# A change to a kernel

A Trainium2 kernel in raw Bass. Each change is traced through the code before it is run; then its result is given, and at the end why.

## The inputs

The reference program's inputs, by name, type and shape:

~~~text
x: float32 [1, 64, 256, 256]
L0_conv_pair: float32 [1, 256, 256, 128]
L0_conv_Wq: float32 [256, 256]
L0_conv_bq: float32 [256]
L0_conv_Wk: float32 [256, 256]
L0_conv_bk: float32 [256]
L0_conv_Wv: float32 [256, 256]
L0_conv_bv: float32 [256]
L0_conv_Wpb: float32 [128, 8]
L0_conv_bpb: float32 [8]
L0_conv_Wo: float32 [256, 256]
L0_conv_bo: float32 [256]
L0_conv_gamma: float32 [256]
L0_conv_beta: float32 [256]
L1_conv_z: float32 [1, 256, 33]
L1_conv_Xw1: float32 [33, 64]
L1_conv_Xb1: float32 [64]
L1_conv_Xw2: float32 [64, 64]
L1_conv_Xb2: float32 [64]
L1_conv_Xw3: float32 [64, 64]
L1_conv_Xb3: float32 [64]
L1_conv_Xwo: float32 [64, 64]
L1_conv_Xfreq: float32 [1, 64]
L1_conv_Yw1: float32 [33, 64]
L1_conv_Yb1: float32 [64]
L1_conv_Yw2: float32 [64, 64]
L1_conv_Yb2: float32 [64]
L1_conv_Yw3: float32 [64, 64]
L1_conv_Yb3: float32 [64]
L1_conv_Ywo: float32 [64, 64]
L1_conv_Yfreq: float32 [1, 64]
L1_conv_bias: float32 [64]
L2_conv_z: float32 [1, 256, 33]
L2_conv_Xw1: float32 [33, 64]
L2_conv_Xb1: float32 [64]
L2_conv_Xw2: float32 [64, 64]
L2_conv_Xb2: float32 [64]
L2_conv_Xw3: float32 [64, 64]
L2_conv_Xb3: float32 [64]
L2_conv_Xwo: float32 [64, 64]
L2_conv_Xfreq: float32 [1, 64]
L2_conv_Yw1: float32 [33, 64]
L2_conv_Yb1: float32 [64]
L2_conv_Yw2: float32 [64, 64]
L2_conv_Yb2: float32 [64]
L2_conv_Yw3: float32 [64, 64]
L2_conv_Yb3: float32 [64]
L2_conv_Ywo: float32 [64, 64]
L2_conv_Yfreq: float32 [1, 64]
L2_conv_bias: float32 [64]
L3_conv_z: float32 [1, 256, 33]
L3_conv_Xw1: float32 [33, 64]
L3_conv_Xb1: float32 [64]
L3_conv_Xw2: float32 [64, 64]
L3_conv_Xb2: float32 [64]
L3_conv_Xw3: float32 [64, 64]
L3_conv_Xb3: float32 [64]
L3_conv_Xwo: float32 [64, 64]
L3_conv_Xfreq: float32 [1, 64]
L3_conv_Yw1: float32 [33, 64]
L3_conv_Yb1: float32 [64]
L3_conv_Yw2: float32 [64, 64]
L3_conv_Yb2: float32 [64]
L3_conv_Yw3: float32 [64, 64]
L3_conv_Yb3: float32 [64]
L3_conv_Ywo: float32 [64, 64]
L3_conv_Yfreq: float32 [1, 64]
L3_conv_bias: float32 [64]
~~~

## The kernel

This version passes the check below.

~~~python
import math
from contextlib import ExitStack
import concourse.bass as bass
from concourse import mybir
import numpy as np
L = 256
D = 256
P = 128
B = L // P
H = 8
HD = D // H
Q = H // 4
C_PAIR = 128
LAYERS = 3
HALF = 64
PAD = L + P
LN_EPS = 1e-5
ROUND = 1.5 * 2.0 ** 23
TWO_PI = (6.28125, 0.0019350051879882812, 3.019916e-07)
PI_BELOW = 3.1415925
PAIR_ROWS = 16
def build(nc, x, xT, pairT, w, wpb, bpb, bcol, brow, zT, w1, w2, fbias, decay, ident, cbias, out):
    fp32 = mybir.dt.float32
    f32r = mybir.dt.float32r
    ALU = mybir.AluOpType
    ACT = mybir.ActivationFunctionType
    N = x.shape[0]
    SCALE = 1.0 / math.sqrt(HD)
    filters_dram = nc.dram_tensor("filters_dram", (LAYERS, P, PAD), fp32, kind="Internal").ap()
    pb_dram = nc.dram_tensor("pb_dram", (H, L, L), fp32, kind="Internal").ap()
    with ExitStack() as ctx:
        def sb(name, shape, dtype=fp32):
            return ctx.enter_context(nc.sbuf_tensor(name, shape, dtype))
        def bank(name):
            return ctx.enter_context(nc.psum_tensor(name, [P, 512], fp32))
        def sem(name):
            return ctx.enter_context(nc.semaphore(name))
        W = sb("W", [P, 4, B, D])
        WS = sb("WS", [P, 4, 2, B, D], f32r)
        wpb_sb = sb("wpb_sb", [P, 32])
        bpb_sb = sb("bpb_sb", [P, 1])
        bcol_sb = sb("bcol_sb", [P, 3, Q])
        bq_scaled = sb("bq_scaled", [P, Q])
        brow_sb = sb("brow_sb", [P, 3, D])
        ident_sb = sb("ident_sb", [P, P])
        cbias_sb = sb("cbias_sb", [P, LAYERS, N])
        minus_half = sb("minus_half", [P, B])
        zT_sb = sb("zT_sb", [P, LAYERS, L])
        w1_sb = sb("w1_sb", [P, LAYERS, HALF])
        w2_sb = sb("w2_sb", [P, 3, LAYERS, HALF])
        fbias_sb = sb("fbias_sb", [P, LAYERS, 4])
        decay_sb = sb("decay_sb", [P, L])
        arg = sb("arg", [P, LAYERS, L])
        turns = sb("turns", [P, LAYERS, L])
        hid = sb("hid", [P, LAYERS, L])
        taps = sb("taps", [P, LAYERS, PAD])
        pair_sb = [sb(f"pair_sb{u}", [P, PAIR_ROWS * L]) for u in range(2)]
        pb_stage = [sb(f"pb_stage{u}", [P, 2, 512]) for u in range(2)]
        PB = sb("PB", [P, H, B, L])
        XT = sb("XT", [P, B, L])
        XR = sb("XR", [P, B, D])
        XTS = sb("XTS", [P, 2, B, L], f32r)
        QK = sb("QK", [P, 2, Q, L])
        QKS = sb("QKS", [P, 4, Q, L], f32r)
        STACK = sb("STACK", [P, 4, 2, Q, L], f32r)
        V = sb("V", [P, B, D])
        PR = sb("PR", [P, H, B, L])
        PT = sb("PT", [P, H, B, L])
        neg_max = sb("neg_max", [P, H, B])
        row_sum = sb("row_sum", [P, H, B])
        inv_sum = sb("inv_sum", [P, H, B])
        AO = sb("AO", [P, 2, Q, L], f32r)
        Y = sb("Y", [P, B, D])
        stats = sb("stats", [P, B, 6])
        mean_var = sb("mean_var", [P, B, 2])
        var_eps = sb("var_eps", [P, B])
        rstd = sb("rstd", [P, B])
        X1 = sb("X1", [P, B, D])
        X = sb("X", [P, B, D])
        U = sb("U", [P, L])
        US = sb("US", [P, 2, L], f32r)
        OUT = sb("OUT", [P, B, D])
        TP = sb("TP", [P, LAYERS, 2, L])
        TYS = sb("TYS", [P, LAYERS, 2, L], f32r)
        S_bank = [bank("S_bank0"), bank("S_bank1")]
        T_bank = [bank("T_bank0"), bank("T_bank1")]
        A_bank = [bank("A_bank0"), bank("A_bank1")]
        C_bank = [bank("C_bank0"), bank("C_bank1")]
        PAIR_BANKS = (T_bank, (A_bank[1], C_bank[1]))
        const_loaded = sem("const_loaded")
        filt_loaded = sem("filt_loaded")
        wpb_loaded = sem("wpb_loaded")
        const_made = sem("const_made")
        ws_ready = sem("ws_ready")
        bq_ready = sem("bq_ready")
        filt_mm = sem("filt_mm")
        filt_step = sem("filt_step")
        filt_sin = sem("filt_sin")
        filt_stored = sem("filt_stored")
        pair_loaded = [sem("pair_loaded0"), sem("pair_loaded1")]
        pb_mm = sem("pb_mm")
        pb_copied = sem("pb_copied")
        pb_stored = [sem("pb_stored0"), sem("pb_stored1")]
        pb_loaded = sem("pb_loaded")
        xt_loaded = sem("xt_loaded")
        xr_loaded = sem("xr_loaded")
        toep_loaded = [sem(f"toep_loaded{l}") for l in range(LAYERS)]
        out_stored = sem("out_stored")
        q_done, q_ready = sem("q_done"), sem("q_ready")
        k_done, k_ready = sem("k_done"), sem("k_ready")
        v_done, v_ready = sem("v_done"), sem("v_ready")
        xts_ready = sem("xts_ready")
        qks_step = sem("qks_step")
        stack_loaded = [sem(f"stack_loaded{c}") for c in range(4)]
        s_done = sem("s_done")
        max_done = sem("max_done")
        exp_done = sem("exp_done")
        inv_done = sem("inv_done")
        norm_done = sem("norm_done")
        t_done = sem("t_done")
        pt_even, pt_odd = sem("pt_even"), sem("pt_odd")
        av_done = sem("av_done")
        ao_high, ao_low = sem("ao_high"), sem("ao_low")
        wo_done = sem("wo_done")
        xr_biased = sem("xr_biased")
        res_done = sem("res_done")
        ln_step = sem("ln_step")
        rstd_ready = sem("rstd_ready")
        x1_ready = sem("x1_ready")
        c_done = sem("c_done")
        u_ready, u_low = sem("u_ready"), sem("u_low")
        tys_step = [sem(f"tys_step{l}") for l in range(LAYERS)]
        x_ready = sem("x_ready")
        dve_idle, pool_idle = sem("dve_idle"), sem("pool_idle")
        def exists(channel):
            return not isinstance(channel, int) or 0 <= channel < N
        def over_channels(eng, step):
            for n in range(3):
                step(n)
            with eng.Fori(3, N - 2) as n:
                step(n)
            for n in range(N - 2, N + 2):
                step(n)
        def wait(eng, s, value):
            if not (isinstance(value, int) and value <= 0):
                eng.wait_ge(s, value)
        def wait_apart(eng, s, value, idle):
            if not (isinstance(value, int) and value <= 0):
                eng.wait_ge(s, value)
                eng.sem_inc(idle, 1)
        def toeplitz_product(psum, lhs, tile, signal):
            for m in range(B):
                cols = slice(m * L, (m + 1) * L)
                nc.tensor.matmul(psum[:, cols], lhs[:, 0, m * P:(m + 1) * P], tile[:, ::-1],
                                 start=True, stop=False)
                last = nc.tensor.matmul(psum[:, m * L + P:(m + 1) * L], lhs[:, 1, m * P:(m + 1) * P],
                                        tile[:, :P - 1:-1], start=False, stop=True)
            last.then_inc(signal, 1)
        def split_toeplitz_product(psum, layer, low_ready, signal):
            def wide(m, up, tp, start=False, stop=False):
                return nc.tensor.matmul(psum[:, m * L:(m + 1) * L], US[:, up, m * P:(m + 1) * P],
                                        TYS[:, layer, tp, ::-1], start=start, stop=stop)
            for m in range(B):
                wide(m, 0, 0, start=True)
                wide(m, 0, 1)
                nc.tensor.matmul(psum[:, m * L + P:(m + 1) * L], U[:, m * P:(m + 1) * P],
                                 TP[:, layer, 1, :P - 1:-1], start=False, stop=False)
                if m == 0:
                    nc.tensor.wait_ge(u_low, low_ready)
                last = wide(m, 1, 0, stop=True)
            last.then_inc(signal, 1)
        PARTS = ((1, 0), (0, 1), (0, 0))
        def project_T(psum, which, signal):
            for m in range(Q):
                for i, (wp, xp) in enumerate(PARTS):
                    for k in range(B):
                        last = nc.tensor.matmul(psum[:, m * L:(m + 1) * L], WS[:, which, wp, k, m * P:(m + 1) * P],
                                                XTS[:, xp, k, :], start=(i + k == 0),
                                                stop=(i + k == len(PARTS) + B - 2))
            last.then_inc(signal, 1)
        def stack(eng, k, c):
            wait(eng, s_done, 8 * (k - 1) + (2 * c + 2))
            eng.wait_ge(qks_step, 4 * k + 4)
            for g, parts in enumerate((slice(0, 3, 2), slice(1, 3, 1), slice(0, 4, 3), slice(1, 4, 2))):
                eng.dma_start(STACK[32 * g:32 * g + 32, c, :, :, :].bitcast(fp32),
                              QKS[32 * c:32 * c + 32, parts, :, :].bitcast(fp32)).then_inc(stack_loaded[c], 16)
        def load_toeplitz(eng, n, layer):
            src = bass.AP(tensor=filters_dram.tensor, offset=filters_dram.offset + n * PAD + layer * P * PAD,
                          ap=[[1, P], [HALF * PAD, 2], [1, L]])
            eng.dma_start(TP[:, layer, :, :], src).then_inc(toep_loaded[layer], 16)
        block = ctx.enter_context(nc.Block())
        @block.sync
        def _(sp):
            def load_pair(u, chunk):
                sp.dma_start(pair_sb[u][:, :], pairT[:, bass.ds(chunk * (PAIR_ROWS * L), PAIR_ROWS * L)])\
                    .then_inc(pair_loaded[u], 16)
            def load_xt(n):
                sp.dma_start(XT[:, :, :], xT[bass.ds(n, 1), :, :].rearrange("a (k p) l -> p (a k) l", p=P))\
                    .then_inc(xt_loaded, 16)
            def load_x(n):
                sp.dma_start(XR[:, :, :], x[bass.ds(n, 1), :, :].rearrange("a (b p) d -> p (a b) d", p=P))\
                    .then_inc(xr_loaded, 16)
            for dst, src in ((zT_sb, zT), (w1_sb, w1), (w2_sb, w2), (fbias_sb, fbias), (decay_sb, decay)):
                sp.dma_start(dst[tuple(slice(None) for _ in src.shape)], src).then_inc(filt_loaded, 16)
            for dst, src in ((wpb_sb, wpb), (bpb_sb, bpb)):
                sp.dma_start(dst[:, :], src).then_inc(wpb_loaded, 16)
            load_pair(0, 0)
            load_pair(1, 1)
            for which in range(4):
                sp.dma_start(W[:, which, :, :], w[which].rearrange("(k p) d -> p k d", p=P)).then_inc(const_loaded, 16)
            for dst, src in ((bcol_sb, bcol), (ident_sb, ident), (cbias_sb, cbias)):
                sp.dma_start(dst[tuple(slice(None) for _ in src.shape)], src).then_inc(const_loaded, 16)
            sp.dma_start(brow_sb[:, :, :], bass.AP(tensor=brow.tensor, offset=brow.offset,
                                                   ap=[[0, P], [D, 3], [1, D]])).then_inc(const_loaded, 16)
            load_xt(0)
            load_x(0)
            def load_pairs(g):
                for u in range(2):
                    sp.wait_ge(pb_mm, 2 * g + (u + 1))
                    load_pair(u, 2 * g + (u + 2))
            def load_pb(b, first, rows, chunks):
                for u in range(2):
                    sp.wait_ge(pb_stored[u], 64 * (chunks // 2))
                src = bass.AP(tensor=pb_dram.tensor, offset=pb_dram.offset + (b * P + first) * L,
                              ap=[[L, rows], [L * L, H], [1, L]])
                sp.dma_start(PB[first:first + rows, :, b, :], src).then_inc(pb_loaded, 16)
            CHUNKS = L // PAIR_ROWS
            half, late = CHUNKS // 4 + 1, CHUNKS // 2 - 1
            with sp.Fori(0, half) as g:
                load_pairs(g)
            load_pb(0, 0, P, CHUNKS // 2)
            with sp.Fori(half, late) as g:
                load_pairs(g)
            sp.wait_ge(xts_ready, 2)
            load_xt(1)
            load_pb(1, 0, P - 2 * PAIR_ROWS, CHUNKS - 2)
            load_pb(1, P - 2 * PAIR_ROWS, 2 * PAIR_ROWS, CHUNKS)
            def step(n):
                def next_toeplitz(layer):
                    if exists(n - 2) and exists(n - 1):
                        sp.wait_ge(c_done, 6 * (n - 2) + (2 * layer + 2))
                        load_toeplitz(sp, n - 1, layer)
                def next_stack(c):
                    if exists(n) and exists(n + 1):
                        stack(sp, n + 1, c)
                next_toeplitz(0)
                next_stack(0)
                next_stack(1)
                if exists(n) and exists(n + 2):
                    sp.wait_ge(xts_ready, 2 * n + 4)
                    load_xt(n + 2)
                next_stack(2)
                next_toeplitz(1)
                if exists(n - 1) and exists(n):
                    sp.wait_ge(res_done, n)
                    load_x(n)
                next_stack(3)
                next_toeplitz(2)
                if exists(n - 2):
                    sp.wait_ge(x_ready, 3 * (n - 2) + 3)
                    sp.dma_start(out[bass.ds(n - 2, 1), :, :].rearrange("a (b p) d -> p (a b) d", p=P),
                                 OUT[:, :, :]).then_inc(out_stored, 16)
            over_channels(sp, step)
            sp.wait_ge(out_stored, 16 * N)
        @block.tensor
        def _(pe):
            def filter_layer(stage):
                if stage:
                    pe.wait_ge(filt_sin, stage)
                for layer in range(LAYERS):
                    dst = S_bank[layer // 2][:, (layer % 2) * L:(layer % 2 + 1) * L]
                    for s in range(2):
                        rows = slice(HALF * s, HALF * (s + 1))
                        lhs = w1_sb[rows, layer, :] if stage == 0 else w2_sb[rows, stage - 1, layer, :]
                        rhs = zT_sb[rows, layer, :] if stage == 0 else hid[rows, layer, :]
                        last = nc.tensor.matmul(dst[rows, :], lhs, rhs, start=True, stop=True)
                last.then_inc(filt_mm, 1)
            def pair_chunk(g, first):
                for u in range(2):
                    pe.wait_ge(pair_loaded[u], 16 * g + 16)
                    if not first:
                        pe.wait_ge(pb_copied, 4 * g + (2 * u - 2))
                    for k in range(2):
                        for c in range(4):
                            run = 4 * k + c
                            last = nc.tensor.matmul(PAIR_BANKS[u][k][32 * c:32 * c + 32, :], wpb_sb[:, :],
                                                    pair_sb[u][:, 512 * run:512 * (run + 1)], start=True, stop=True)
                    last.then_inc(pb_mm, 1)
            pe.wait_ge(filt_loaded, 16 * 5)
            filter_layer(0)
            pe.wait_ge(wpb_loaded, 32)
            for stage in range(1, 4):
                pair_chunk(stage - 1, stage == 1)
                filter_layer(stage)
            pair_chunk(3, False)
            pe.wait_ge(xts_ready, 2)
            pe.wait_ge(ws_ready, 2)
            project_T(C_bank[0], 0, q_done)
            project_T(A_bank[0], 1, k_done)
            with pe.Fori(4, L // PAIR_ROWS // 2) as g:
                pair_chunk(g, False)
            pe.wait_ge(pb_copied, 2 * (L // PAIR_ROWS))
            def scores(n, h):
                if not exists(n):
                    return
                if h % 2 == 0:
                    pe.wait_ge(stack_loaded[h // 2], 64 * n + 64)
                if isinstance(n, int) and n == 0 and h == 0:
                    pe.wait_ge(filt_step, 1 + 3 * 9 + LAYERS)
                wait(pe, max_done, 16 * n + (2 * h - 2))
                for b in range(B):
                    last = nc.tensor.matmul(S_bank[h % 2][:, b * L:(b + 1) * L],
                                            STACK[:, h // 2, 0, h % 2, b * P:(b + 1) * P],
                                            STACK[:, h // 2, 1, h % 2, :], start=True, stop=True)
                last.then_inc(s_done, 1)
            def values(n):
                if not exists(n):
                    return
                pe.wait_ge(k_ready, 2 * n + 2)
                for t in range(B):
                    for i, (wp, xp) in enumerate(PARTS):
                        for k in range(B):
                            last = nc.tensor.matmul(A_bank[0][:, t * D:(t + 1) * D],
                                                    XTS[:, xp, k, t * P:(t + 1) * P], WS[:, 2, wp, k, :],
                                                    start=(i + k == 0), stop=(i + k == len(PARTS) + B - 2))
                last.then_inc(v_done, 1)
            def transposes(n, h):
                if not exists(n):
                    return
                pe.wait_ge(norm_done, 16 * n + (2 * h + 2))
                wait(pe, (pt_even, pt_odd)[h % 2], 4 * n + h // 2)
                for b in range(B):
                    for j in range(B):
                        last = nc.tensor.transpose(T_bank[h % 2][:, j * L + b * P:j * L + (b + 1) * P],
                                                   PR[:, h, b, j * P:(j + 1) * P], ident_sb[:, :])
                last.then_inc(t_done, 1)
            def attend(n, q):
                if not exists(n):
                    return
                pe.wait_ge(pt_even, 4 * n + (2 * q + 2))
                pe.wait_ge(pt_odd, 4 * n + (2 * q + 2))
                if q == 0:
                    pe.wait_ge(v_ready, n + 1)
                    wait(pe, res_done, n)
                else:
                    pe.wait_ge(ao_low, 2 * n + 1)
                for j in range(B):
                    for c in range(4):
                        h = 4 * q + c
                        last = nc.tensor.matmul(A_bank[1][32 * c:32 * c + 32, q * L:(q + 1) * L],
                                                V[:, j, HD * h:HD * (h + 1)], PT[:, h, j, :],
                                                start=(j == 0), stop=(j == B - 1))
                last.then_inc(av_done, 1)
            def project_out(n):
                if not exists(n):
                    return
                pe.wait_ge(ao_low, 2 * n + 2)
                for b in range(B):
                    for i, (wp, ap) in enumerate(PARTS):
                        for k in range(Q):
                            last = nc.tensor.matmul(A_bank[1][:, b * D:(b + 1) * D],
                                                    AO[:, ap, k, b * P:(b + 1) * P], WS[:, 3, wp, k, :],
                                                    start=(i + k == 0), stop=(i + k == len(PARTS) + Q - 2))
                last.then_inc(wo_done, 1)
            def next_q(k):
                if not exists(k):
                    return
                pe.wait_ge(xts_ready, 2 * k + 2)
                wait(pe, u_low, 3 * (k - 3) + 1)
                project_T(C_bank[0], 0, q_done)
            def next_k(k):
                if not exists(k):
                    return
                pe.wait_ge(v_ready, k)
                project_T(A_bank[0], 1, k_done)
            def conv(m, layer, side):
                if not exists(m):
                    return
                if side == 0:
                    pe.wait_ge(toep_loaded[layer], 16 * m + 16)
                    if layer == 0:
                        pe.wait_ge(x1_ready, 2 * m + 2)
                        wait(pe, u_low, 3 * m)
                    else:
                        pe.wait_ge(x_ready, 3 * m + layer)
                    if layer < 2:
                        last_q = 2 * m + 6 + 2 * layer
                        pe.wait_ge(q_ready, min(last_q, 2 * N) if isinstance(m, int) else last_q)
                    toeplitz_product(C_bank[0], X if layer else X1, TP[:, layer, 0, :], c_done)
                else:
                    pe.wait_ge(u_ready, 3 * m + (layer + 1))
                    if layer == 0:
                        wait(pe, x_ready, 3 * m)
                    pe.wait_ge(tys_step[layer], 2 * m + 2)
                    split_toeplitz_product(C_bank[1], layer, 3 * m + (layer + 1), c_done)
            def step(n):
                scores(n, 0)
                values(n)
                transposes(n - 1, 6)
                scores(n, 1)
                transposes(n - 1, 7)
                conv(n - 2, 0, 0)
                scores(n, 2)
                attend(n - 1, 1)
                transposes(n, 0)
                next_q(n + 1)
                scores(n, 3)
                conv(n - 2, 0, 1)
                transposes(n, 1)
                next_k(n + 1)
                scores(n, 4)
                conv(n - 2, 1, 0)
                transposes(n, 2)
                project_out(n - 1)
                scores(n, 5)
                conv(n - 2, 1, 1)
                transposes(n, 3)
                scores(n, 6)
                transposes(n, 4)
                scores(n, 7)
                conv(n - 2, 2, 0)
                attend(n, 0)
                conv(n - 2, 2, 1)
                transposes(n, 5)
            over_channels(pe, step)
        @block.scalar
        def _(act):
            def sine(stage):
                act.wait_ge(filt_step, 1 + 9 * (stage + 1))
                nc.scalar.activation(hid[:, :, :], arg[:, :, :], ACT.Sin).then_inc(filt_sin, 1)
            def pair_chunk(g, first):
                for u in range(2):
                    act.wait_ge(pb_mm, 2 * g + (u + 1))
                    if not first:
                        act.wait_ge(pb_stored[u], 64 * g)
                    for k in range(2):
                        nc.scalar.activation(pb_stage[u][:, k, :], PAIR_BANKS[u][k][:, :], ACT.Identity,
                                             bias=bpb_sb[:, 0:1]).then_inc(pb_copied, 1)
                    act.wait_ge(pb_copied, 4 * g + (2 * u + 2))
                    for c in range(4):
                        dst = bass.AP(tensor=pb_dram.tensor,
                                      offset=pb_dram.offset + (2 * g + u) * (PAIR_ROWS * L) + c * 512,
                                      ap=[[L * L, H], [4 * 512, 2], [1, 512]])
                        act.dma_start(dst, pb_stage[u][32 * c:32 * c + H, :, :]).then_inc(pb_stored[u], 16)
            act.wait_ge(wpb_loaded, 32)
            for stage in range(3):
                sine(stage)
                pair_chunk(stage, stage == 0)
            act.wait_ge(filt_step, 1 + 3 * 9 + LAYERS)
            for layer in range(LAYERS):
                act.dma_start(filters_dram[layer], taps[:, layer, :]).then_inc(filt_stored, 16)
            act.wait_ge(const_loaded, 16 * 8)
            nc.scalar.mul(bq_scaled[:, :], bcol_sb[:, 0, :], SCALE).then_inc(bq_ready, 1)
            pair_chunk(3, False)
            def copy_q(n):
                act.wait_ge(q_done, n + 1)
                wait(act, qks_step, 4 * n - 2)
                for q in range(Q):
                    nc.scalar.activation(QK[:, 0, q, :], C_bank[0][:, q * L:(q + 1) * L], ACT.Identity,
                                         bias=bq_scaled[:, q:q + 1], scale=SCALE).then_inc(q_ready, 1)
            def copy_k(n):
                act.wait_ge(k_done, n + 1)
                wait(act, qks_step, 4 * n)
                for q in range(Q):
                    nc.scalar.activation(QK[:, 1, q, :], A_bank[0][:, q * L:(q + 1) * L], ACT.Identity,
                                         bias=bcol_sb[:, 1, q:q + 1]).then_inc(k_ready, 1)
            act.wait_ge(bq_ready, 1)
            copy_q(0)
            copy_k(0)
            pair_chunk(4, False)
            act.wait_ge(filt_stored, 16 * LAYERS)
            for layer in range(LAYERS):
                load_toeplitz(act, 0, layer)
            for c in range(4):
                stack(act, 0, c)
            with act.Fori(5, L // PAIR_ROWS // 2) as g:
                pair_chunk(g, False)
            def exps(n, h, blocks=range(B)):
                if not exists(n):
                    return
                for b in blocks:
                    act.wait_ge(max_done, 16 * n + (2 * h + b + 1))
                    nc.scalar.activation(PR[:, h, b, :], PR[:, h, b, :], ACT.Exp, bias=neg_max[:, h, b:b + 1],
                                         scale=-1.0, accum_out=row_sum[:, h, b:b + 1]).then_inc(exp_done, 1)
            def copy_v(n):
                if not exists(n):
                    return
                act.wait_ge(v_done, n + 1)
                wait(act, av_done, 2 * n)
                nc.scalar.copy(V[:, :, :], A_bank[0][:, :]).then_inc(v_ready, 1)
            def copy_pt(n, h):
                if not exists(n):
                    return
                act.wait_ge(t_done, 8 * n + (h + 1))
                nc.scalar.copy(PT[:, h, :, :], T_bank[h % 2][:, :]).then_inc((pt_even, pt_odd)[h % 2], 1)
            def copy_ao(n, q):
                if not exists(n):
                    return
                act.wait_ge(av_done, 2 * n + (q + 1))
                nc.scalar.activation(AO[:, 0, q, :], A_bank[1][:, q * L:(q + 1) * L], ACT.Identity,
                                     bias=bcol_sb[:, 2, q:q + 1]).then_inc(ao_high, 1)
            def copy_u(m, layer):
                if not exists(m):
                    return
                act.wait_ge(c_done, 6 * m + (2 * layer + 1))
                nc.scalar.copy(US[:, 0, :], C_bank[0][:, 0:L])
                nc.scalar.copy(U[:, :], C_bank[0][:, L:2 * L]).then_inc(u_ready, 1)
            def step(n):
                exps(n, 0)
                copy_pt(n - 1, 6)
                exps(n, 1)
                copy_u(n - 2, 0)
                exps(n, 2)
                copy_ao(n - 1, 1)
                copy_v(n)
                copy_pt(n, 0)
                if exists(n + 1):
                    copy_q(n + 1)
                exps(n, 3)
                if exists(n + 1):
                    copy_k(n + 1)
                exps(n, 4)
                copy_u(n - 2, 1)
                copy_pt(n, 2)
                exps(n, 5)
                copy_pt(n, 3)
                exps(n, 6, (0,))
                copy_u(n - 2, 2)
                exps(n, 6, (1,))
                copy_pt(n, 4)
                exps(n, 7)
                copy_ao(n, 0)
                copy_pt(n, 5)
            over_channels(act, step)
        @block.vector
        def _(dve):
            steps = [0]
            def chained(ins):
                steps[0] += 1
                ins.then_inc(filt_step, 1)
                dve.wait_ge(filt_step, steps[0])
            chained(nc.vector.memset(taps[:, :, :], 0.0))
            dve.wait_ge(filt_loaded, 16 * 5)
            for stage in range(3):
                dve.wait_ge(filt_mm, stage + 1)
                for layer in range(LAYERS):
                    chained(nc.vector.tensor_scalar(arg[:, layer, :],
                                                    S_bank[layer // 2][:, (layer % 2) * L:(layer % 2 + 1) * L],
                                                    fbias_sb[:, layer, stage:stage + 1], fbias_sb[:, layer, 3:4],
                                                    ALU.add, ALU.mult))
                chained(nc.vector.tensor_scalar(turns[:, :, :], arg[:, :, :], 1.0 / (2.0 * math.pi), ROUND,
                                                ALU.mult, ALU.add))
                chained(nc.vector.tensor_scalar_sub(turns[:, :, :], turns[:, :, :], ROUND))
                for part in TWO_PI:
                    chained(nc.vector.scalar_tensor_tensor(arg[:, :, :], turns[:, :, :], -part, arg[:, :, :],
                                                           ALU.mult, ALU.add))
                chained(nc.vector.tensor_scalar(arg[:, :, :], arg[:, :, :], PI_BELOW, -PI_BELOW, ALU.min, ALU.max))
            dve.wait_ge(filt_mm, 4)
            for layer in range(LAYERS):
                chained(nc.vector.tensor_tensor(taps[:, layer, 0:L],
                                                S_bank[layer // 2][:, (layer % 2) * L:(layer % 2 + 1) * L],
                                                decay_sb[:, :], ALU.mult))
            dve.wait_ge(const_loaded, 16 * 8)
            flat = "p w k d -> p w (k d)"
            nc.vector.tensor_copy(WS[:, :, 0, :, :].rearrange(flat), W[:, :, :, :].rearrange(flat)).then_inc(ws_ready, 1)
            dve.wait_ge(ws_ready, 1)
            nc.vector.tensor_tensor(WS[:, :, 1, :, :].rearrange(flat), W[:, :, :, :].rearrange(flat),
                                    WS[:, :, 0, :, :].bitcast(fp32).rearrange(flat), ALU.subtract).then_inc(ws_ready, 1)
            def split(n, which, ready):
                if not exists(n):
                    return
                dve.wait_ge(ready, 2 * n + 2)
                if which == 0:
                    for c in range(4):
                        wait(dve, stack_loaded[c], 64 * n)
                flat = "p q l -> p (q l)"
                high, low = QKS[:, 2 * which, :, :], QKS[:, 2 * which + 1, :, :]
                nc.vector.tensor_copy(high.rearrange(flat), QK[:, which, :, :].rearrange(flat)).then_inc(qks_step, 1)
                dve.wait_ge(qks_step, 4 * n + (2 * which + 1))
                nc.vector.tensor_tensor(low.rearrange(flat), QK[:, which, :, :].rearrange(flat),
                                        high.bitcast(fp32).rearrange(flat), ALU.subtract).then_inc(qks_step, 1)
            split(0, 0, q_ready)
            split(0, 1, k_ready)
            dve.wait_ge(pb_loaded, 16 * 3)
            def next_image(m, layer):
                dve.wait_ge(c_done, 6 * m + (2 * layer + 2))
                if layer == LAYERS - 1:
                    wait(dve, out_stored, 16 * m)
                dst = OUT if layer == LAYERS - 1 else X
                nc.vector.scalar_tensor_tensor(dst[:, :, :].rearrange("p b d -> p (b d)"),
                                               (X if layer else X1)[:, :, :].rearrange("p b d -> p (b d)"),
                                               cbias_sb[:, layer, bass.ds(m, 1)], C_bank[1][:, :],
                                               ALU.mult, ALU.add).then_inc(x_ready, 1)
            def image(m, layer):
                if exists(m):
                    next_image(m, layer)
            def image_low(m, layer):
                if not exists(m):
                    return
                dve.wait_ge(u_ready, 3 * m + (layer + 1))
                nc.vector.tensor_tensor(US[:, 1, :], C_bank[0][:, 0:L], US[:, 0, :].bitcast(fp32), ALU.subtract)\
                    .then_inc(u_low, 1)
            def maxima(n, h):
                if not exists(n):
                    return
                wait_apart(dve, s_done, 8 * n + (h + 1), dve_idle)
                for b in range(B):
                    nc.vector.tensor_tensor_reduce(out=PR[:, h, b, :], in0=S_bank[h % 2][:, b * L:(b + 1) * L],
                                                   in1=PB[:, h, b, :], scale=-1.0, scalar=3.0e38, op0=ALU.add,
                                                   op1=ALU.min, accum_out=neg_max[:, h, b:b + 1])\
                        .then_inc(max_done, 1)
            def inverse(n, h):
                if not exists(n):
                    return
                dve.wait_ge(exp_done, 16 * n + (2 * h + 2))
                nc.vector.reciprocal(inv_sum[:, h, :], row_sum[:, h, :]).then_inc(inv_done, 1)
            def copy_pt(n, h):
                if not exists(n):
                    return
                dve.wait_ge(t_done, 8 * n + (h + 1))
                nc.vector.tensor_copy(PT[:, h, :, :].rearrange("p j i -> p (j i)"), T_bank[1][:, :])\
                    .then_inc(pt_odd, 1)
            def attention_low(n, q):
                if not exists(n):
                    return
                dve.wait_ge(ao_high, 2 * n + (q + 1))
                nc.vector.scalar_tensor_tensor(AO[:, 1, q, :], A_bank[1][:, q * L:(q + 1) * L],
                                               bcol_sb[:, 2, q:q + 1], AO[:, 0, q, :].bitcast(fp32),
                                               ALU.add, ALU.subtract).then_inc(ao_low, 1)
            def residual(n):
                if not exists(n):
                    return
                dve.wait_ge(wo_done, n + 1)
                dve.wait_ge(xr_biased, n + 1)
                wait(dve, x1_ready, 2 * n)
                nc.vector.tensor_tensor(Y[:, :, :].rearrange("p b d -> p (b d)"), A_bank[1][:, :],
                                        XR[:, :, :].rearrange("p b d -> p (b d)"), ALU.add).then_inc(res_done, 1)
            def statistics(n):
                if not exists(n):
                    return
                dve.wait_ge(res_done, n + 1)
                for b in range(B):
                    nc.vector.bn_stats(stats[:, b, :], Y[:, b, :]).then_inc(ln_step, 1)
            def centre(n):
                if not exists(n):
                    return
                wait_apart(dve, ln_step, 7 * n + 2, dve_idle)
                for b in range(B):
                    nc.vector.bn_aggr(mean_var[:, b, :], stats[:, b, :]).then_inc(ln_step, 1)
                dve.wait_ge(ln_step, 7 * n + 4)
                nc.vector.tensor_scalar_add(var_eps[:, :], mean_var[:, :, 1], LN_EPS).then_inc(ln_step, 1)
                for b in range(B):
                    nc.vector.scalar_tensor_tensor(Y[:, b, :], Y[:, b, :], mean_var[:, b, 0:1], brow_sb[:, 1, :],
                                                   ALU.subtract, ALU.mult).then_inc(ln_step, 1)
            def normalised(n):
                if not exists(n):
                    return
                dve.wait_ge(ln_step, 7 * n + 7)
                dve.wait_ge(rstd_ready, n + 1)
                wait(dve, x_ready, 3 * n - 2)
                for b in range(B):
                    nc.vector.scalar_tensor_tensor(X1[:, b, :], Y[:, b, :], rstd[:, b:b + 1], brow_sb[:, 2, :],
                                                   ALU.mult, ALU.add).then_inc(x1_ready, 1)
            def step(n):
                maxima(n, 0)
                attention_low(n - 1, 0)
                copy_pt(n - 1, 7)
                inverse(n, 0)
                maxima(n, 1)
                maxima(n, 2)
                inverse(n, 1)
                image_low(n - 2, 0)
                inverse(n, 2)
                attention_low(n - 1, 1)
                maxima(n, 3)
                image(n - 2, 0)
                split(n + 1, 0, q_ready)
                inverse(n, 3)
                copy_pt(n, 1)
                maxima(n, 4)
                split(n + 1, 1, k_ready)
                inverse(n, 4)
                image_low(n - 2, 1)
                maxima(n, 5)
                image(n - 2, 1)
                residual(n - 1)
                maxima(n, 6)
                inverse(n, 5)
                statistics(n - 1)
                maxima(n, 7)
                image_low(n - 2, 2)
                inverse(n, 6)
                centre(n - 1)
                inverse(n, 7)
                normalised(n - 1)
                image(n - 2, 2)
            over_channels(dve, step)
        @block.gpsimd
        def _(pool):
            nc.gpsimd.memset(minus_half[:, :], -0.5).then_inc(const_made, 1)
            pool.wait_ge(const_made, 1)
            pool.wait_ge(const_loaded, 16 * 8)
            def split_xt(n):
                wait_apart(pool, xt_loaded, 16 * n + 16, pool_idle)
                wait_apart(pool, v_done, n, pool_idle)
                nc.gpsimd.tensor_scalar(XTS[:, 0, :, :], XT[:, :, :], 1.0, 1.0, ALU.mult, ALU.mult)\
                    .then_inc(xts_ready, 1)
                pool.wait_ge(xts_ready, 2 * n + 1)
                nc.gpsimd.tensor_tensor(XTS[:, 1, :, :], XT[:, :, :], XTS[:, 0, :, :].bitcast(fp32), ALU.subtract)\
                    .then_inc(xts_ready, 1)
            def split_toeplitz(m, layer):
                if not exists(m):
                    return
                wait_apart(pool, toep_loaded[layer], 16 * m + 16, pool_idle)
                wait_apart(pool, c_done, 6 * (m - 1) + (2 * layer + 2), pool_idle)
                nc.gpsimd.tensor_scalar(TYS[:, layer, 0, :], TP[:, layer, 1, :], 1.0, 1.0, ALU.mult, ALU.mult)\
                    .then_inc(tys_step[layer], 1)
                pool.wait_ge(tys_step[layer], 2 * m + 1)
                nc.gpsimd.tensor_tensor(TYS[:, layer, 1, :], TP[:, layer, 1, :],
                                        TYS[:, layer, 0, :].bitcast(fp32), ALU.subtract).then_inc(tys_step[layer], 1)
            split_xt(0)
            split_toeplitz(0, 0)
            def normalise(n, h):
                if not exists(n):
                    return
                wait_apart(pool, inv_done, 8 * n + (h + 1), pool_idle)
                for b in range(B):
                    nc.gpsimd.tensor_scalar(PR[:, h, b, :], PR[:, h, b, :], inv_sum[:, h, b:b + 1], 1.0,
                                            ALU.mult, ALU.mult).then_inc(norm_done, 1)
            def bias_x(n):
                if not exists(n):
                    return
                pool.wait_ge(xr_loaded, 16 * n + 16)
                for b in range(B):
                    last = nc.gpsimd.tensor_tensor(XR[:, b, :], XR[:, b, :], brow_sb[:, 0, :], ALU.add)
                last.then_inc(xr_biased, 1)
            def deviation(n):
                if not exists(n):
                    return
                pool.wait_ge(ln_step, 7 * n + 5)
                nc.gpsimd.tensor_tensor(rstd[:, :], var_eps[:, :], minus_half[:, :], ALU.pow).then_inc(rstd_ready, 1)
            def step(n):
                normalise(n - 1, 7)
                if exists(n + 1):
                    split_xt(n + 1)
                normalise(n, 0)
                split_toeplitz(n - 2, 1)
                normalise(n, 1)
                normalise(n, 2)
                split_toeplitz(n - 2, 2)
                normalise(n, 3)
                if exists(n - 2):
                    split_toeplitz(n - 1, 0)
                bias_x(n - 1)
                normalise(n, 4)
                normalise(n, 5)
                deviation(n - 1)
                normalise(n, 6)
            over_channels(pool, step)
def kernel(**inputs):
    import concourse.bacc as bacc
    from concourse.bass_utils import run_bass_kernel_spmd as run
    a = {k: np.asarray(v) for k, v in inputs.items()}
    f32 = np.float32
    x = a["x"][0]
    n = x.shape[0]
    def on_partitions(blocks, width):
        t = np.zeros((P,) + width, f32)
        for s, per_layer in enumerate(blocks):
            for layer, arr in enumerate(per_layer):
                t[HALF * s:HALF * s + arr.shape[0], layer, :arr.shape[1]] = arr
        return t
    def filt(name):
        return [[a[f"L{layer}_conv_{s}{name}"] for layer in range(1, 4)] for s in "XY"]
    zT = on_partitions([[a[f"L{layer}_conv_z"][0, ::-1].T for layer in range(1, 4)]] * 2, (LAYERS, L))
    w1 = on_partitions(filt("w1"), (LAYERS, HALF))
    w2 = np.stack([on_partitions(filt(k), (LAYERS, HALF)) for k in ("w2", "w3", "wo")], 1)
    fbias = np.zeros((P, LAYERS, 4), f32)
    for k, name in enumerate(("b1", "b2", "b3", "freq")):
        for s, arrs in enumerate(filt(name)):
            for layer, arr in enumerate(arrs):
                fbias[HALF * s:HALF * (s + 1), layer, k] = arr.reshape(-1)
    t = np.linspace(0.0, 1.0, L).astype(f32)
    deltas = np.linspace(math.log(0.01) / 1.5, math.log(0.01) / 0.3, n).astype(f32)
    window = np.exp(-np.abs(deltas)[:, None].astype(np.float64) * t[None, ::-1]).astype(f32)
    decay = np.zeros((P, L), f32)
    decay[0:n] = window / (2 * L)
    decay[HALF:HALF + n] = window
    by_pair = np.arange(D).reshape(4, 2, HD).transpose(1, 0, 2).reshape(D)
    wpb = np.zeros((C_PAIR, 32), f32)
    wpb[:, :H] = a["L0_conv_Wpb"]
    bpb = np.zeros((4, 32), f32)
    bpb[:, :H] = a["L0_conv_bpb"]
    arrays = {
        "x": x,
        "xT": x.transpose(0, 2, 1),
        "pairT": a["L0_conv_pair"][0].transpose(2, 0, 1).reshape(C_PAIR, L * L),
        "w": np.stack([a["L0_conv_Wq"][:, by_pair], a["L0_conv_Wk"][:, by_pair], a["L0_conv_Wv"], a["L0_conv_Wo"]]),
        "wpb": wpb,
        "bpb": bpb.reshape(P, 1),
        "bcol": np.stack([b.reshape(Q, P).T for b in
                          (a["L0_conv_bq"][by_pair], a["L0_conv_bk"][by_pair], a["L0_conv_bv"])], 1),
        "brow": np.stack([a[f"L0_conv_{k}"] for k in ("bo", "gamma", "beta")]),
        "zT": zT, "w1": w1, "w2": w2, "fbias": fbias, "decay": decay,
        "ident": np.eye(P, dtype=f32),
        "cbias": np.broadcast_to(np.stack([a[f"L{layer}_conv_bias"] for layer in range(1, 4)]), (P, LAYERS, n)),
    }
    arrays = {f"in_{k}": np.ascontiguousarray(v) for k, v in arrays.items()}
    nc = bacc.Bacc("TRN2", target_bir_lowering=False, num_devices=1)
    args = [nc.dram_tensor(k, v.shape, mybir.dt.from_np(v.dtype), kind="ExternalInput").ap() for k, v in arrays.items()]
    args.append(nc.dram_tensor("out", (n, L, D), mybir.dt.float32, kind="ExternalOutput").ap())
    build(nc, *args)
    got = run(nc, [arrays], core_ids=[0])
    return got.results[0]["out"].reshape(1, n, L, D)
~~~

## The check

Each version is built for the chip and then run in the instruction-level simulator with its race detector on. The run must end, and the outputs must be finite and agree with the reference within bounds. A version can fail by a data race, a semaphore race, a deadlock, NaN or inf, wrong values, a read of memory that it has not written, or a refusal by the build. The simulator fills memory that was never written with NaN and refuses most reads of bytes that still belong to an earlier tile.

## Change 1, to the kernel above

~~~diff
--- before.py
+++ after.py
@@ -226,13 +226,14 @@
                 sp.dma_start(PB[first:first + rows, :, b, :], src).then_inc(pb_loaded, 16)
             CHUNKS = L // PAIR_ROWS
             half, late = CHUNKS // 4 + 1, CHUNKS // 2 - 1
-            with sp.Fori(0, half) as g:
+            load_pairs(0)
+            sp.wait_ge(xts_ready, 2)
+            load_xt(1)
+            with sp.Fori(1, half) as g:
                 load_pairs(g)
             load_pb(0, 0, P, CHUNKS // 2)
             with sp.Fori(half, late) as g:
                 load_pairs(g)
-            sp.wait_ge(xts_ready, 2)
-            load_xt(1)
             load_pb(1, 0, P - 2 * PAIR_ROWS, CHUNKS - 2)
             load_pb(1, P - 2 * PAIR_ROWS, 2 * PAIR_ROWS, CHUNKS)
             def step(n):
@@ -297,9 +298,6 @@
             pe.wait_ge(ws_ready, 2)
             project_T(C_bank[0], 0, q_done)
             project_T(A_bank[0], 1, k_done)
-            with pe.Fori(4, L // PAIR_ROWS // 2) as g:
-                pair_chunk(g, False)
-            pe.wait_ge(pb_copied, 2 * (L // PAIR_ROWS))
             def scores(n, h):
                 if not exists(n):
                     return
@@ -393,9 +391,16 @@
                         wait(pe, x_ready, 3 * m)
                     pe.wait_ge(tys_step[layer], 2 * m + 2)
                     split_toeplitz_product(C_bank[1], layer, 3 * m + (layer + 1), c_done)
+            values(0)
+            next_q(1)
+            with pe.Fori(4, L // PAIR_ROWS // 2) as g:
+                pair_chunk(g, False)
+            pe.wait_ge(pb_copied, 2 * (L // PAIR_ROWS))
             def step(n):
+                early = isinstance(n, int) and n == 0
                 scores(n, 0)
-                values(n)
+                if not early:
+                    values(n)
                 transposes(n - 1, 6)
                 scores(n, 1)
                 transposes(n - 1, 7)
@@ -403,7 +408,8 @@
                 scores(n, 2)
                 attend(n - 1, 1)
                 transposes(n, 0)
-                next_q(n + 1)
+                if not early:
+                    next_q(n + 1)
                 scores(n, 3)
                 conv(n - 2, 0, 1)
                 transposes(n, 1)
@@ -468,13 +474,15 @@
             copy_q(0)
             copy_k(0)
             pair_chunk(4, False)
+            stack(act, 0, 0)
+            stack(act, 0, 1)
+            with act.Fori(5, L // PAIR_ROWS // 2) as g:
+                pair_chunk(g, False)
+            stack(act, 0, 2)
+            stack(act, 0, 3)
             act.wait_ge(filt_stored, 16 * LAYERS)
             for layer in range(LAYERS):
                 load_toeplitz(act, 0, layer)
-            for c in range(4):
-                stack(act, 0, c)
-            with act.Fori(5, L // PAIR_ROWS // 2) as g:
-                pair_chunk(g, False)
             def exps(n, h, blocks=range(B)):
                 if not exists(n):
                     return
@@ -508,8 +516,8 @@
             def step(n):
                 exps(n, 0)
                 copy_pt(n - 1, 6)
+                copy_u(n - 2, 0)
                 exps(n, 1)
-                copy_u(n - 2, 0)
                 exps(n, 2)
                 copy_ao(n - 1, 1)
                 copy_v(n)
@@ -668,8 +676,8 @@
                 inverse(n, 0)
                 maxima(n, 1)
                 maxima(n, 2)
+                image_low(n - 2, 0)
                 inverse(n, 1)
-                image_low(n - 2, 0)
                 inverse(n, 2)
                 attention_low(n - 1, 1)
                 maxima(n, 3)
@@ -687,8 +695,8 @@
                 maxima(n, 6)
                 inverse(n, 5)
                 statistics(n - 1)
+                image_low(n - 2, 2)
                 maxima(n, 7)
-                image_low(n - 2, 2)
                 inverse(n, 6)
                 centre(n - 1)
                 inverse(n, 7)
~~~

### Trace

1. The hunks, in order.
 - sync: the pair-load loop is split. `load_pairs(0)` comes first, then `sp.wait_ge(xts_ready, 2)` and `load_xt(1)`, then `Fori(1, half)`. Touches pair_sb, XT, pair_loaded, xt_loaded, pb_mm, xts_ready.
 - tensor, removal: the loop `Fori(4, 8)` of `pair_chunk` and the wait on pb_copied leave their place after `project_T(A_bank[0], 1, k_done)`.
 - tensor, insertion: `values(0)`, `next_q(1)`, then that loop and wait, ahead of `step`. Touches A_bank[0], C_bank[0], XTS, WS, k_ready, v_done, xts_ready, q_done.
 - tensor, `step`: for integer n = 0, `values(n)` and `next_q(n + 1)` are skipped.
 - scalar: after `pair_chunk(4, False)` come stacks 0 and 1, chunks 5 to 7, stacks 2 and 3, and only then the filt_stored wait and the three `load_toeplitz(act, 0, layer)`. Touches STACK, QKS, TP, toep_loaded, stack_loaded.
 - scalar `step`: `copy_u(n - 2, 0)` moves before `exps(n, 1)`.
 - vector: `image_low(n - 2, 0)` moves before `inverse(n, 1)`.
 - vector: `image_low(n - 2, 2)` moves before `maxima(n, 7)`.

2. Sync counts. CHUNKS = 256 // 16 = 16, half = 5, late = 7. `load_pairs(0)` waits pb_mm >= 1 and 2, and loads chunks 2 and 3. The loop g = 1..4 waits up to pb_mm 10 and loads chunks 4 to 11; g = 5, 6 loads 12 to 15. Every chunk is loaded once. Does the early `load_xt(1)` overwrite XT too soon? It waits xts_ready >= 2, and the second increment comes from the Pool subtraction, the last read of XT for channel 0. Could xt_loaded's wait of 16 be met by a mixture of two DMAs? The second load is issued only after `split_xt(0)` has consumed the full first 16, so no. This hunk closes.

3. Can sync stall at xts_ready 2? Pool reaches `split_xt(0)` after const_loaded 128 and xt_loaded 16, and both sets of DMAs are issued before `load_pairs`. `wait_apart(pool, v_done, 0, ...)` is skipped for value 0. xts_ready reaches 2, so sync continues.

4. Inserted `values(0)`. It waits `k_ready` >= 2, which comes from `copy_k(0)` on ACT. That needs k_done 1, from `project_T(A_bank[0], 1, k_done)` earlier on PE. The wait also orders the overwrite of A_bank[0] after ACT's reads. XTS and WS were awaited by xts_ready 2 and ws_ready 2. v_done becomes 1.

 Does ACT reach `copy_k(0)`? It needs chunks 0 to 3 from PE, all issued before the projections, plus filt_step, filt_stored's issue, const_loaded and bq_ready, none of which depends on the new code beyond sync's xts_ready 2 wait, met in step 3. It does.

5. Would `next_q(1)` overwrite C_bank[0] before `copy_q(0)` has read it? The function itself has no q_ready wait. PE has already seen k_ready >= 2, and `copy_k(0)` follows `copy_q(0)` on ACT, whose queue the Trainium skill's PSUM page gives as strict FIFO. The two reads of C_bank[0] precede the signalling activation. The suspicion closes on that order.

6. What meets the wait in `next_q(1)`? The lines are `pe.wait_ge(xts_ready, 2 * k + 2)` with k = 1, so xts_ready >= 4. The u_low value is 3 * (1 - 3) + 1 = -5 and is skipped. Increments 3 and 4 of xts_ready come from `split_xt(1)`, called in Pool's `step(0)`.

 Its inputs are xt_loaded >= 32, supplied by the moved `load_xt(1)`, and v_done >= 1, supplied by `values(0)`. Those two are available. The remaining question is whether Pool reaches `step(0)`.

7. Pool's program before the channel loop is `split_xt(0)` followed by `split_toeplitz(0, 0)`. For m = 0 `exists(0)` holds, and the first line is `wait_apart(pool, toep_loaded[layer], 16 * m + 16, pool_idle)`, that is toep_loaded[0] >= 16. The c_done wait has value 6 * (-1) + 2 = -4 and is skipped. Pool therefore stands before `split_xt(1)` until toep_loaded[0] reaches 16.

8. Who increments toep_loaded[0]? There are two callers of `load_toeplitz`. Sync's `next_toeplitz(0)` requires `exists(n - 2) and exists(n - 1)`, so its first issue is at n = 2, for channel 1. The channel 0 load is ACT's `load_toeplitz(act, 0, 0)`. After the change ACT runs `copy_k(0)`, `pair_chunk(4, False)`, stacks 0 and 1, chunks 5 to 7, stacks 2 and 3, `act.wait_ge(filt_stored, 48)`, then that load.

9. Can ACT pass `pair_chunk(4, False)`? With g = 4, u = 0 it executes `act.wait_ge(pb_mm, 2 * g + (u + 1))`, that is pb_mm >= 9. PE issues `pair_chunk` for g = 0..3 before the projections, giving 2 * 4 = 8. The ninth increment comes from `Fori(4, L // PAIR_ROWS // 2)`, now placed after `next_q(1)`. PE is stopped there on xts_ready >= 4.

 The cycle is complete: PE at `next_q(1)` waits for Pool's `split_xt(1)`; Pool at `split_toeplitz(0, 0)` waits for ACT's `load_toeplitz(act, 0, 0)`; ACT at `pair_chunk(4, False)` waits for PE's chunk 4. In the earlier order PE ran chunk 4 without any xts_ready 4 wait, so ACT could go on to the Toeplitz loads.

10. Can another engine break it? Sync, having loaded chunks 8 and 9 at g = 3 (pb_mm 8), stands at g = 4, where it needs pb_mm >= 9. DVE finishes `split(0, 0)` and `split(0, 1)` and then waits pb_loaded >= 48, which sync has not issued. Neither increments xts_ready or pb_mm, and sync's own Toeplitz loads, the first at n = 2, come only behind its pb_mm wait. The stop is the same on every schedule.

11. The remaining hunks. The `early` flag in PE's step removes exactly the two calls hoisted, so v_done and q_done would not be counted twice. `copy_u(n - 2, 0)` one place earlier needs c_done 6m + 1 from `conv(n - 2, 0, 0)`, which PE issues after `scores(n, 1)` and `transposes(n - 1, 7)`, neither needing `exps(n, 1)` in channel n. `image_low(n - 2, 0)` follows `maxima(n, 2)`; its u_ready comes from that copy. `image_low(n - 2, 2)` before `maxima(n, 7)` needs u_ready from `copy_u(n - 2, 2)`, fed by `conv(n - 2, 2, 0)`. PE issues that conv after `scores(n, 7)`, which needs max_done 16n + 12 (through `maxima(n, 5)`), and after `transposes(n, 4)`, which needs normalised head 4; neither waits for `maxima(n, 7)`. ACT reaches that copy after `exps(n, 6, (0,))`, served by `maxima(n, 6)`. No second cycle appears, and execution does not get that far.

12. Before the stop, the new accesses are `load_xt(1)` and `values(0)`, closed in steps 2 and 4, so no race is forecast to come first. The three-engine cycle of step 9 is certain and independent of timing. The forecast is a hang during the prologue.

Verdict before the run: it deadlocks (chance of passing: 2 in 100).

### Result

The version deadlocked.

~~~text
DeadlockException: Deadlock detected!
simulate(): machine quiescent with 29 timeline(s) still parked — deadlock:
  core 0 I-1946: parked on SemWait { wait: SyncWait { sync_type: semaphore, id: 112, ant_name: Some("pb_mm"), wait_mode: sem_ge_imm, wait_value: Some(9), wait_reg: None }, receive_overhead_ns: 4 }
  core 0 I-2625: parked on SemWait { wait: SyncWait { sync_type: semaphore, id: 116, ant_name: Some("pb_loaded"), wait_mode: sem_ge_imm, wait_value: Some(48), wait_reg: None }, receive_overhead_ns: 11 }
  core 0 I-3343: parked on SemWait { wait: SyncWait { sync_type: semaphore, id: 119, ant_name: Some("toep_loaded0"), wait_mode: sem_ge_imm, wait_value: Some(16), wait_reg: None }, receive_overhead_ns: 8 }
  core 0 I-3809: parked on SemWait { wait: SyncWait { sync_type: semaphore, id: 112, ant_name: Some("pb_mm"), wait_mode: sem_ge_reg, wait_value: None, wait_reg: Some("SP_tmp_84") }, receive_overhead_ns: 0 }
  core 0 I-539: parked on SemWait { wait: SyncWait { sync_type: semaphore, id: 129, ant_name: Some("xts_ready"), wait_mode: sem_ge_imm, wait_value: Some(4), wait_reg: None }, receive_overhead_ns: 29 }
[cut]
~~~

## Trying a fix

Step 9 found this cycle: the message shows its xts_ready 4 (PE) and toep_loaded0 16 (Pool) waits; pb_mm 9 fits ACT. Only `split_xt(1)` supplies xts_ready 4, so it must precede `split_toeplitz(0, 0)`, once, which keeps every hoist of the change.

~~~diff
--- before.py
+++ after.py
@@ -728,4 +728,5 @@
                                         TYS[:, layer, 0, :].bitcast(fp32), ALU.subtract).then_inc(tys_step[layer], 1)
             split_xt(0)
+            split_xt(1)
             split_toeplitz(0, 0)
             def normalise(n, h):
@@ -750,5 +751,5 @@
             def step(n):
                 normalise(n - 1, 7)
-                if exists(n + 1):
+                if exists(n + 1) and not (isinstance(n, int) and n == 0):
                     split_xt(n + 1)
                 normalise(n, 0)
~~~

`split_xt(1)` needs only xt_loaded 32 from sync's hoisted load and v_done 1 from `values(0)`, both reachable without chunk 4. PE then passes `next_q(1)`, and ACT reaches the Toeplitz loads. The guard in `step` keeps xts_ready at two per channel. The XTS overwrite stays behind v_done 1. The remaining risk is a fault in the moved copies or in the early C_bank[0] write, whose order rests on ACT's queue order before k_ready 2. Chance of passing: 88 in 100.

The patched version passed the check.

The run confirms that the cycle is gone and that the moved copies and the early C_bank[0] write bring no fault in the simulator; the patched version was not run on a chip. The patch cures the fault and keeps the hoists; `split_toeplitz(0, 0)` merely starts behind `split_xt(1)`. "must precede" is too strong: issuing ACT's filt_stored wait and channel 0 load before `pair_chunk(4, False)` would also serve, giving up their later place.

## Why change 1 failed

The rule comes from the code: an engine's later increments cannot satisfy a wait that precedes them in its own queue. Before the change, Pool's order was the same, but PE issued chunk 4 ahead of every wait that needed `split_xt(1)`. A chip would hang too (not run); the Trainium skill's debugging page names unsatisfiable semaphore waits as a usual cause of hangs.

The trace in hindsight. The forecast was right, by the right cause. Step 9 decided it, resting on steps 6 to 8. Step 10's two bystanders are printed as well: DVE's wait, and SP's register wait, whose value the message does not give and step 10 works out as 9.

Step 11 named no second fault. The failing run stopped before those reordered lines; the patched version keeps them and ran to the end, though no run tested them alone. No step leaned on a left-out line.

To carry over. When a block that contains waits is hoisted, in any engine's queue, over work that feeds other engines, follow each hoisted wait back through the incrementing engine's whole earlier program, prologue calls included, and see whether any wait there needs the work that was jumped, directly or through a further engine.
